# A change to a kernel

A Trainium2 kernel in raw Bass for eight cores. Each change is traced through the code before it is run; then its result is given, and at the end why.

## The inputs

From the reference program:

~~~python
kernel_name = 'mk_seq_postln_d4_jaxref_r8_7d17a3'
~~~

The reference program's inputs, by name, type and shape, before any split over the cores:

~~~text
L0_attn_x: float32 [16, 256, 128]
L0_attn_Wq: float32 [128, 128]
L0_attn_bq: float32 [128]
L0_attn_Wdown: float32 [128, 32]
L0_attn_bdown: float32 [32]
L0_attn_Wup: float32 [32, 256]
L0_attn_bup: float32 [256]
L0_attn_Wout: float32 [128, 128]
L0_attn_bout: float32 [128]
L0_ffn_wg1: float32 [128, 32]
L0_ffn_bg1: float32 [32]
L0_ffn_wg2: float32 [32, 8]
L0_ffn_w_in: float32 [8, 128, 256]
L0_ffn_w_out: float32 [8, 256, 128]
L1_attn_w_down_q: float32 [64, 128]
L1_attn_w_down_kv: float32 [64, 128]
L1_attn_w_up_q: float32 [1024, 64]
L1_attn_w_up_k: float32 [1024, 64]
L1_attn_w_up_v: float32 [1024, 64]
L1_attn_w_out: float32 [128, 1024]
L1_attn_ln_scale: float32 [128]
L1_attn_ln_bias: float32 [128]
L1_ffn_g_shared: float32 [128]
L1_ffn_W1_s: float32 [2, 128, 512]
L1_ffn_b1_s: float32 [2, 512]
L1_ffn_W2_s: float32 [2, 512, 128]
L1_ffn_b2_s: float32 [2, 128]
L1_ffn_g_routed: float32 [128]
L1_ffn_W1_r: float32 [8, 128, 512]
L1_ffn_b1_r: float32 [8, 512]
L1_ffn_W2_r: float32 [8, 512, 128]
L1_ffn_b2_r: float32 [8, 128]
L1_ffn_centroids: float32 [128, 8]
L2_attn_in_proj_w: float32 [512, 128]
L2_attn_conv_w: float32 [256, 4]
L2_attn_conv_b: float32 [256]
L2_attn_x_proj_w: float32 [40, 256]
L2_attn_dt_proj_w: float32 [256, 8]
L2_attn_dt_proj_b: float32 [256]
L2_attn_A_log: float32 [256, 16]
L2_attn_D: float32 [256]
L2_attn_out_proj_w: float32 [128, 256]
L2_ffn_shared_w1: float32 [512, 128]
L2_ffn_shared_w2: float32 [128, 512]
L2_ffn_experts_w1: float32 [8, 512, 128]
L2_ffn_experts_w2: float32 [8, 128, 512]
L2_ffn_gate_w: float32 [8, 128]
L3_attn_Wq: float32 [128, 128]
L3_attn_bq: float32 [128]
L3_attn_Wk: float32 [128, 128]
L3_attn_bk: float32 [128]
L3_attn_Wv: float32 [128, 128]
L3_attn_bv: float32 [128]
L3_attn_Wo: float32 [128, 128]
L3_attn_bo: float32 [128]
L3_ffn_w_gate: float32 [352, 128]
L3_ffn_w_up: float32 [352, 128]
L3_ffn_w_down: float32 [128, 352]
~~~

## The kernel

This version passes the check below. Parts that the changes do not touch are left out, as marked.

~~~python
from collections import namedtuple
from contextlib import ExitStack
import concourse.bass as bass
from concourse import mybir
F32, F32R, BF16 = mybir.dt.float32, mybir.dt.float32r, mybir.dt.bfloat16
ALU = mybir.AluOpType
ACT = mybir.ActivationFunctionType
AX = mybir.AxisListType
P = 128
NCORES = 8
SEQS, T, D = 16, 256, 128
S = SEQS // NCORES
NTOK = S * T
# ... lines 14 to 27 left out
        self.eng, self.sem, self.k = eng, sem, 0
# ... lines 29 to 36 left out
class Tail:
# ... lines 38 to 41 left out
        def sem(name):
            return prog.semaphore(f"{room.tag}_{name}{s}")
# ... lines 44 to 67 left out
    def act(self, act):
        act.wait_ge(self.xt_ps, 1)
        act.activation(self.prog.XH[:, self.cols], self.turn_ps, ACT.Copy).then_inc(self.xh_kept, 1)
# ... lines 71 to 75 left out
class Program:
# ... lines 77 to 163 left out
    def load_x(self, first):
        nc, I = self.nc, self.ins
# ... lines 166 to 177 left out
        def scalar(act):
            act.wait_ge(xt_loaded, 16)
            act.activation(self.XH[:], xt_in, ACT.Copy).then_inc(x_high, 1)
# ... lines 181 to 186 left out
    def head_attention(self, sb):
        nc, I, ps = self.nc, self.ins, self.ps
        H, DH, DL = 16, 8, 32
        SCALE = 1.0 / float(DH) ** 0.5
        def sem(name):
            return self.semaphore("a0_" + name)
# ... lines 193 to 209 left out
        def setup_scalar(act):
            act.wait_ge(w_loaded, 32)
            act.activation(wh[:], w_in[:], ACT.Copy)
            act.activation(uh[:], up_in[:], ACT.Copy).then_inc(split, 1)
# ... lines 214 to 218 left out
        def main(load):
# ... lines 220 to 225 left out
            bA, bB, bC, bD = ([ps[4 * s + n] for s in range(S)] for n in range(4))
# ... lines 227 to 232 left out
            by_pool = sem("pool_products_ready")
# ... lines 234 to 251 left out
            def gpsimd(pool, ahead):
# ... lines 253 to 260 left out
                qk_products(pool, s, t).then_inc(by_pool, 1)
# ... lines 262 to 268 left out
            def scalar(act, ahead):
                load.scalar(act)
                act.wait_ge(loaded, LOADED)
                for s in range(S):
                    act.wait_ge(lat_ps[s], 1)
                    act.activation(lat_h[s][:], bB[s][0:DL, 0:T], ACT.Identity, bias=vec[0:DL, 2:3]).then_inc(lat_half[s], 1)
                for s in range(S):
                    act.wait_ge(v_ps[s], 1)
                    act.activation(qkv[s][:, 2, :], bB[s][:, T:2 * T], ACT.Identity, bias=vec[:, 5:6]).then_inc(v_done[s], 1)
                for s in range(S):
                    for t in range(KC):
                        act.wait_ge(tok_ps[s], t + 1)
                        act.activation(tok[s][:, t, 0:2, :, :].rearrange("p k h d -> p (k h d)"),
                                       (bA, bC)[t][s][:, 0:2 * D], ACT.Copy).then_inc(tok_kept[s], 1)
                for s in range(S):
                    for t in range(KC):
                        act.wait_ge(vtok_ps[s], t + 1)
                        act.activation(tok[s][:, t, 2, :, :].rearrange("p h d -> p (h d)"),
                                       (bA, bC)[t][s][:, 2 * D:3 * D], ACT.Copy).then_inc(vtok_kept[s], 1)
# ... lines 288 to 292 left out
                for s in range(S):
                    act.wait_ge(ont_ps[s], 1)
                    act.activation(ot[s][:], bB[s][:, 0:T], ACT.Copy).then_inc(ont_kept[s], 1)
                for s in range(S):
                    tail[s].act(act)
            def tensor(pe, ahead):
# ... lines 299 to 302 left out
                for s in range(S):
                    xh, xl = self.XH[:, s * T:(s + 1) * T], self.XL[:, s * T:(s + 1) * T]
                    mm3(nc, bB[s][0:DL, 0:T], wh[:, 2 * D:NW], wl[:, 2 * D:NW], xh, xl).then_inc(lat_ps[s], 1)
# ... lines 306 to 309 left out
                for s in range(S):
                    pe.wait_ge(lat_split[s], 1)
                    for r, o_ in enumerate((bC[s][:, 0:T], bC[s][:, T:2 * T], bB[s][:, T:2 * T])):
# ... lines 313 to 330 left out
                for s in range(S):
                    pe.wait_ge(on_done[s], KC)
                    for t in range(KC):
                        m = nc.tensor.transpose(bB[s][:, t * P:(t + 1) * P],
# ... lines 335 to 344 left out
            def vector(dve, ahead):
# ... lines 346 to 350 left out
                for s in range(S):
                    dve.wait_ge(lat_half[s], 1)
                    v.scalar_tensor_tensor(lat_l[s][:], bB[s][0:DL, 0:T], vec[0:DL, 2:3], lat_h[s][:].bitcast(F32),
# ... lines 354 to 363 left out
                for s in range(S):
                    for t in range(KC):
                        hgd = prod[s][:, t, :].rearrange("p (h g d) -> p h g d", h=H, g=H)
                        if (s, t) == POOL_TILE:
                            dve.wait_ge(by_pool, 1)
# ... lines 369 to 396 left out
    def mixture(self, sb, router, act_fn, n_shared, ht, rms=False, biases=False, turned=True,
                high_by="scalar"):
        nc, I, ps, tag = self.nc, self.ins, self.ps, sb.tag
# ... lines 400 to 403 left out
        NB = NTOK
# ... lines 405 to 414 left out
        def sem(name):
            return self.semaphore(f"{tag}_{name}")
# ... lines 417 to 442 left out
        def setup_scalar(act):
            for e in range(EARLY):
                act.wait_ge(first_loaded[e], 16)
                act.activation(w_h[:, e, :], w_in[:, e, :], ACT.Copy).then_inc(first_high, 1)
            act.wait_ge(wr_loaded, 16 * len(loads))
            if biases:
                act.activation(b2h[:], b2[:], ACT.Copy)
            act.activation(wrh[:], wr_in[:], ACT.Copy).then_inc(wr_high, 1)
# ... lines 451 to 472 left out
        def main():
            V, ta, te, tb_, s1, s2 = (sb(n, [P, NTILE, NR]) for n in ("V", "ta", "te", "tb", "s1", "s2"))
            m1, m2 = sb("m1", [P, NTILE]), sb("m2", [P, NTILE])
            gst = sb("gst", [2 * GK, NB], F32R)
            hh, hl = sb("hh", [P, HR, NB], F32R), sb("hl", [P, HR, NB], F32R)
            gsb, tmp, acc = sb("gsb", [P, 2, NB]), sb("tmp", [P, 2, NB]), sb("acc", [P, NB])
            if router == "mlp":
                hid_r = sb("hid_r", [32, NB])
            if rms:
                st, mv, ve, rs, xn = (sb("st", [P, NTILE, 6]), sb("mv", [P, NTILE, 2]), sb("ve", [P, NTILE]),
                                      sb("rs", [P, NTILE]), sb("xn", [P, NTILE, D]))
                RH, RL = sb("RH", [P, 2, NB], F32R), sb("RL", [P, 2, NB], F32R)
# ... lines 485 to 506 left out
            def scalar_rounded(k):
                return sum(rounded_by_scalar(n) for n in range(k + 1))
            def pieces(k):
                return slice(k // 3, k // 3 + 1) if k and k % 3 == 0 else slice(0)
            def x_parts(e):
                if rms:
                    g = 0 if e < n_shared else 1
                    return RH[:, g, :], RL[:, g, :]
# ... lines 515 to 544 left out
            def scalar(act, ahead):
                def split(e):
# ... lines 547 to 550 left out
                    act.activation(w_h[:, e % WR, :], w_in[:, e % RAW, :], ACT.Copy).then_inc(w_high, 1)
# ... lines 552 to 559 left out
                if rms:
                    act.wait_ge(rnt_ps, 1)
                    for g in range(2):
                        act.activation(RH[:, g, :], ps[bG][:], ACT.Copy, scale=gains[:, g:g + 1]).then_inc(rh_done, 1)
                for k in range(NU):
# ... lines 565 to 570 left out
                    if rounded_by_scalar(k):
# ... lines 572 to 574 left out
                        act.activation(hh[:, k % HR, :], hidden, ACT.Copy).then_inc(h_high_act, 1)
                    if k == GT:
                        act.wait_ge(gt_ps, 1)
                        act.activation(gst[:], ps[bR][0:2 * GK, :], ACT.Copy).then_inc(gt_high, 1)
                    for r in range(NR):
                        if gate_at(r) == k:
# ... lines 581 to 583 left out
                            act.activation(gsb[:, r % 2, :], ps[bG][:], ACT.Copy).then_inc(gbc_kept, 1)
# ... lines 585 to 587 left out
                    if n_shared and k == n_shared * ht + LAG - 1:
# ... lines 589 to 592 left out
                        act.activation(acc[:], ps[bO[0]][:], ACT.Copy).then_inc(acc_done, 1)
# ... lines 594 to 689 left out
            def vector(dve, ahead):
# ... lines 691 to 756 left out
                def rms_low(g):
                    dve.wait_ge(rh_done, 2)
                    v.scalar_tensor_tensor(RL[:, g, :], ps[bG][:], gains[:, g:g + 1], RH[:, g, :].bitcast(F32),
# ... lines 760 to 814 left out
    def latent_attention(self, sb):
        nc, I, ps = self.nc, self.ins, self.ps
# ... lines 817 to 832 left out
        def sem(name):
            return self.semaphore("a1_" + name)
# ... lines 835 to 848 left out
        def setup_scalar(act):
            for n in range(NUP):
                act.wait_ge(up_loaded[n], 16)
                act.activation(UH[:, n, :], up_in[:, n, :], ACT.Copy).then_inc(up_high, 1)
            act.wait_ge(loaded, 80)
            act.activation(wdh[:], wd_in[:], ACT.Copy).then_inc(wd_high, 1)
# ... lines 855 to 867 left out
        def main():
# ... lines 869 to 945 left out
            def scalar(act, ahead):
                for j in range(0, RQK, HPB // HPC):
                    act.activation(KH[:, j:j + HPB // HPC, :, :].rearrange("p j u t -> p (j u) t"), sel[:], ACT.Copy)
                for i in range(S):
                    act.wait_ge(hf_done, i + 1)
                    act.activation(hh[:, i * T:(i + 1) * T], hf[:, i * T:(i + 1) * T], ACT.Copy).then_inc(hh_done, 1)
                for i in range(S):
                    act.wait_ge(c_ps, i + 1)
                    act.activation(C[:, :, i * T:(i + 1) * T], ps[bLAT[i]][:].rearrange("p (r t) -> p r t", r=2),
                                   ACT.Copy).then_inc(ch_done, 1)
# ... lines 956 to 960 left out
                def high(g, r):
# ... lines 962 to 965 left out
                    for u, rows in enumerate(HEAD_ROWS):
                        h = act.activation((QH, KH)[r][rows, g % RQK, u, :], qk[rows, m % RT, :], ACT.Copy)
                    h.then_inc(hi_done, 1)
                    if r:
                        if g >= RKC:
                            act.wait_ge(klow_done, g - RKC + 1)
                        act.activation(kc[:, g % RKC, :], qk[:, m % RT, :], ACT.Copy).then_inc(kc_done, 1)
                def turned(w):
# ... lines 974 to 978 left out
                    act.activation(ot[:, j:j + 2, :], ps[bOT[i]][:].rearrange("p (j t) -> p j t", j=2),
                                   ACT.Copy).then_inc(ot_kept, 1)
                act.wait_ge(zeroed, 2)
                for c in range(STEPS):
# ... lines 983 to 991 left out
                    if batch_at(c) is not None:
# ... lines 993 to 997 left out
                        for u, rows in enumerate(MAX_ROWS):
                            m = act.activation(QL[rows, j:j + 2, u, :], ps[bM][0:MR, 0:T].unsqueeze(1).broadcast_to([MR, 2, T]),
                                               ACT.Copy)
                        m.then_inc(nm_kept, 1)
                    for i, k, half in values_at(c):
# ... lines 1003 to 1006 left out
                        act.activation(va[:, k, half * 8:(half + 1) * 8, 0:DH], ps[bank][:].rearrange("p (h d) -> p h d", d=DH),
                                       ACT.Copy).then_inc(v_kept, 1)
# ... lines 1009 to 1168 left out
                dve.wait_ge(rs_done, 1)
                for t in range(NTILE):
                    m = v.tensor_scalar(xn[:, t * P:(t + 1) * P], self.X[:, t, :], mv[:, t, 0:1], rs[:, t:t + 1], ALU.subtract, ALU.mult)
                m.then_inc(xn_done, 1)
                dve.wait_ge(xnt_ps, 1)
                for i in range(S):
                    cols = slice(i * T, (i + 1) * T)
                    v.tensor_scalar(hf[:, cols], ps[bPRE][:, cols], ln[:, 0:1], ln[:, 1:2], ALU.mult, ALU.add).then_inc(hf_done, 1)
                for i in range(S):
                    cols = slice(i * T, (i + 1) * T)
                    dve.wait_ge(hh_done, i + 1)
                    v.tensor_tensor(hl[:, cols], hf[:, cols], hh[:, cols].bitcast(F32), ALU.subtract).then_inc(hl_done, 1)
                for i in range(S):
                    cols = slice(i * T, (i + 1) * T)
                    dve.wait_ge(ch_done, i + 1)
                    for r, rows in enumerate(LO_ROWS):
                        m = v.tensor_tensor(C[rows, r, cols], ps[bLAT[i]][rows, r * T:(r + 1) * T],
                                            C[rows, r, cols].bitcast(F32), ALU.subtract)
                    m.then_inc(cl_done, 1)
                def product(g, r):
                    m = 2 * g + r
                    dve.wait_ge(qk_ps, m + 1)
                    if m >= RT:
                        dve.wait_ge(add_done, m - RT + 1)
                    v.tensor_tensor(rt[:, m % RT, :], ps[bQK[r]][:], cs[:], ALU.mult).then_inc(rt_done, 1)
                def q_low(g):
                    dve.wait_ge(hi_done, 2 * g + 1)
                    if g == 0:
                        dve.wait_ge(zeroed, 2)
                    for u, rows in enumerate(HEAD_ROWS):
                        m = v.tensor_tensor(QL[rows, g % RQK, u, :], qk[rows, 2 * g % RT, :],
                                            QH[rows, g % RQK, u, :].bitcast(F32), ALU.subtract)
                    m.then_inc(qlow_done, 1)
                def maximum(g, u):
                    n = 2 * g + u
                    dve.wait_ge(s_ps, n + 1)
                    v.tensor_reduce(negm[:, n // HPB, :, n % HPB:n % HPB + 1], ps[bM][:].rearrange("p (t k) -> p t k", t=KC),
                                    AX.X, ALU.max, negate=True).then_inc(max_done, 1)
                def normalise(g):
                    i, j = divmod(g, NJ)
                    dve.wait_ge(pv_done, 2 * g + 2)
                    heads = ps[bPV[g % 2]][:, 0:KC * HPC * DV].rearrange("p (t u e) -> p t u e", t=KC, u=HPC)
                    if g:
                        dve.wait_ge(on_done, g)
                    v.reciprocal(rec[:], heads[:, :, :, DH]).then_inc(rec_done, 1)
                    dve.wait_ge(rec_done, g + 1)
                    if i:
                        dve.wait_ge(ot_ps, j // 2 + 1)
                    v.tensor_tensor(o[:, :, HPC * j:HPC * (j + 1), :], heads[:, :, :, 0:DH],
                                    rec[:].unsqueeze(3).broadcast_to([P, KC, HPC, DH]), ALU.mult).then_inc(on_done, 1)
                for c in range(STEPS):
                    x = c - MAX_LAG
                    if c < NG and not projected_early(c):
                        for r in range(2):
                            product(c, r)
                    if 0 <= x < NG:
                        maximum(x, 0)
                    if 1 <= c <= NG:
                        q_low(c - 1)
                    if 0 <= x < NG:
                        maximum(x, 1)
                    for n, y in enumerate(weighed_at(c)):
                        normalise(y)
                        if projected_early(c + 1):
                            product(c + 1, n)
                    if c == STATS0:
                        tail[0].dve_stats(dve, link)
                    if c == NORM0:
                        tail[0].dve_norm(dve)
                    if c == LOW0:
                        tail[0].dve_low(dve)
                    if c == NG + 1:
                        ahead(dve)
                tail[1].dve_stats(dve, link)
                tail[1].dve_norm(dve)
                tail[1].dve_low(dve)
            return Engines(sync, gpsimd, scalar, tensor, vector)
        return setup, main
    def selective_scan(self, sb):
        nc, I, ps = self.nc, self.ins, self.ps
# ... lines 1249 to 1255 stand in the diff
        w_in, wh, wl = sb("w_in", [P, 4 * P]), sb("wh", [P, 4 * P], F32R), sb("wl", [P, 4 * P], F32R)
        xp_w, dt_w, out_w = sb("xp_w", [P, NCH, P]), sb("dt_w", [P, NCH * P]), sb("out_w", [P, NCH, D])
        sel = sb("sel", [64, 2 * NST * P], F32R)
        cw, cvec, a_log, am = sb("cw", [P, NCH, KCONV]), sb("cvec", [P, NCH, 3]), sb("a_log", [P, NCH, NST]), sb("a", [P, NCH, NST])
        w_loaded, loaded, sel_loaded, w_high = (sem("weights_loaded"), sem("constants_loaded"), sem("selectors_loaded"),
                                                sem("weights_high"))
        loads = ((xp_w, "m2_xp"), (dt_w, "m2_dt"), (out_w, "m2_out"), (cw, "m2_cw"), (cvec, "m2_cvec"), (a_log, "m2_alog"))
        def setup_sync(sp):
            sp.dma_start(w_in[:], I["m2_w"]).then_inc(w_loaded, 16)
            for dst, src in loads:
                sp.dma_start(dst[:], I[src]).then_inc(loaded, 16)
        def setup_scalar(act):
            act.wait_ge(w_loaded, 16)
            act.activation(wh[:], w_in[:], ACT.Copy).then_inc(w_high, 1)
        def setup_gpsimd(pool):
            pool.dma_start(sel[:], I["m2_sel"]).then_inc(sel_loaded, 16)
            pool.wait_ge(w_high, 1)
            pool.tensor_tensor(wl[:], w_in[:], wh[:].bitcast(F32), ALU.subtract)
            pool.wait_ge(loaded, 16 * len(loads))
            pool.wait_ge(sel_loaded, 16)
        setup = Engines(setup_sync, setup_gpsimd, setup_scalar, idle, idle)
        def main():
            sz, xt, delta, dx, cv = (sb(n, [P, NCH, NB]) for n in ("sz", "xt", "delta", "dx", "cv"))
# ... lines 1279 to 1288 stand in the diff
            dbl_ps, dt_kept, bc_kept, bc_low, dp_ps = (sem("bcdt_ready"), sem("dt_kept"), sem("bc_high"), sem("bc_low"),
                                                       sem("dt_ready"))
            ab_done, en_done, rl_done, lw_done, dx_done = (sem("abs_done"), sem("exp_done"), sem("relu_done"), sem("ln_done"),
                                                           sem("delta_ready"))
# ... lines 1293 to 1298 stand in the diff
                ahead(sp)
# ... lines 1300 to 1306 stand in the diff
                        pool.wait_ge(sum_done, q - RC + 1)
                    pool.tensor_tensor(hc[:, q % RC, :], h[:, q % RH, :], cs[:, n % 2, :], ALU.mult).then_inc(hc_done, 1)
                for s in range(S):
                    tail[s].pool(pool)
            def scalar(act, ahead):
                for k in range(NCH):
                    act.wait_ge(xz_ps, NCH + k + 1)
                    act.activation(sz[:, k, :], ps[bZ[k]][:], ACT.Silu).then_inc(sz_done, 1)
                for k in range(NCH):
                    act.wait_ge(conv_done, k + 1)
                    act.activation(xt[:, k, :], cv[:, k, :], ACT.Silu, bias=cvec[:, k, 0:1]).then_inc(xt_done, 1)
                act.wait_ge(dbl_ps, 1)
                act.activation(dbl[DT, :], ps[bDBL][DT, :], ACT.Copy).then_inc(dt_kept, 1)
                act.activation(bc[0:32, :], ps[bDBL][0:32, :], ACT.Copy)
                act.activation(bc_hi[32:64, :], ps[bDBL][32:64, :], ACT.Copy).then_inc(bc_kept, 1)
                act.activation(am[:, 0, :], a_log[:, 0, :], ACT.Exp)
                ahead(act)
                for k in range(NCH):
                    act.wait_ge(dp_ps, k + 1)
                    act.activation(ab[:, k, :], ps[bDP[k]][:], ACT.Abs, bias=cvec[:, k, 1:2]).then_inc(ab_done, 1)
                for k in range(NCH):
                    act.wait_ge(ab_done, k + 1)
                    act.activation(en[:, k, :], ab[:, k, :], ACT.Exp, scale=-1.0).then_inc(en_done, 1)
                for k in range(NCH):
                    act.activation(rl[:, k, :], ps[bDP[k]][:], ACT.Relu, bias=cvec[:, k, 1:2]).then_inc(rl_done, 1)
                for k in range(NCH):
                    act.wait_ge(en_done, k + 1)
                    act.activation(lw[:, k, :], en[:, k, :], ACT.Ln, bias=1.0).then_inc(lw_done, 1)
                act.activation(am[:, 1, :], a_log[:, 1, :], ACT.Exp).then_inc(a_exp, 1)
                act.wait_ge(a_neg, 1)
                for q in range(NQ):
                    n, k = divmod(q, NCH)
                    if q < NCH:
                        act.wait_ge(dx_done, k + 1)
                    if q >= RA:
                        act.wait_ge(h_done, q - RA + 1)
                    act.activation(after_first(dA[q % RA]), after_first(delta[:, k, :]), ACT.Exp,
                                   scale=am[:, k, n:n + 1]).then_inc(dA_done, 1)
                    if k == 0:
                        act.wait_ge(c_ps, n + 1)
# ... lines 1347 to 1352 stand in the diff
                for bank, k in ((bX[0], 0), (bX[1], 1), (bZ[0], 2), (bZ[1], 3)):
                    s = slice(k * P, (k + 1) * P)
                    mm3(nc, ps[bank][:], wh[:, s], wl[:, s], self.XH[:], self.XL[:]).then_inc(xz_ps, 1)
                ahead(pe)
                for k in range(NCH):
                    pe.wait_ge(xt_done, k + 1)
                    m = nc.tensor.matmul(ps[bDBL][:], xp_w[:, k, :], xt[:, k, :], start=(k == 0), stop=(k == NCH - 1))
                m.then_inc(dbl_ps, 1)
                pe.wait_ge(dt_kept, 1)
                for k in range(NCH):
                    nc.tensor.matmul(ps[bDP[k]][:], dt_w[DT, k * P:(k + 1) * P], dbl[DT, :], start=True,
                                     stop=True).then_inc(dp_ps, 1)
# ... lines 1365 to 1371 stand in the diff
                    if n >= 2:
                        pe.wait_ge(c_kept, n - 1)
                    nc.tensor.matmul(ps[bC[n % 2]][:], sel[:, (NST + n) * P:(NST + n + 1) * P], bc[:], start=True,
                                     stop=True).then_inc(c_ps, 1)
                broadcast(0)
                broadcast(1)
                pe.wait_ge(sz_done, NCH)
                for q in range(NQ):
                    n, k = divmod(q, NCH)
                    if k == 0 and n + 2 < NST:
                        broadcast(n + 2)
                    pe.wait_ge(hc_done, q + 1)
                    nc.tensor.matmul(ps[bY[k]][:], self.idF[:], hc[:, q % RC, :], start=(n == 0),
                                     stop=(n == NST - 1)).then_inc(sum_done, 1)
                for s in range(S):
                    pe.wait_ge(y_done, s + 1)
                    for t in range(KC):
                        for k in range(NCH):
                            m = nc.tensor.matmul(tail[s].out_ps[:, t * P:(t + 1) * P],
                                                 y[:, k, s * T + t * P:s * T + (t + 1) * P], out_w[:, k, :],
                                                 start=(k == 0), stop=(k == NCH - 1))
                    m.then_inc(tail[s].y_ps, 1)
                for s in range(S):
                    tail[s].pe(pe)
            def vector(dve, ahead):
                v = nc.vector
                link = Chain(dve, chain)
                for k in range(NCH):
                    dve.wait_ge(xz_ps, k + 1)
                    src, dst = (t.rearrange("p (s t) -> p s t", s=S) for t in (ps[bX[k]][:], cv[:, k, :]))
                    link(v.tensor_scalar(dst, src, cw[:, k, KCONV - 1:KCONV], None, ALU.mult))
                    for back in range(1, KCONV):
                        w = cw[:, k, KCONV - 1 - back:KCONV - back]
                        m = v.scalar_tensor_tensor(dst[:, :, back:], src[:, :, 0:T - back], w, dst[:, :, back:], ALU.mult, ALU.add)
                        if back < KCONV - 1:
                            link(m)
                    m.then_inc(conv_done, 1)
                ahead(dve)
                dve.wait_ge(bc_kept, 1)
                v.tensor_tensor(bc[32:64, :], ps[bDBL][32:64, :], bc_hi[32:64, :].bitcast(F32), ALU.subtract).then_inc(bc_low, 1)
                for k in range(NCH):
                    dve.wait_ge(en_done, k + 1)
                    v.tensor_scalar(one[:, k, :], en[:, k, :], 1.0, 1.0, ALU.add, ALU.subtract).then_inc(one_done, 1)
                for k in range(NCH):
                    dve.wait_ge(rl_done, k + 1)
                    v.tensor_tensor(rl[:, k, :], rl[:, k, :], en[:, k, :], ALU.add).then_inc(sp_step, 1)
                for k in range(NCH):
                    dve.wait_ge(one_done, k + 1)
                    dve.wait_ge(sp_step, k + 1)
                    v.tensor_tensor(rl[:, k, :], rl[:, k, :], one[:, k, :], ALU.subtract).then_inc(sp_step, 1)
                for k in range(NCH):
                    dve.wait_ge(lw_done, k + 1)
                    dve.wait_ge(sp_step, NCH + k + 1)
                    v.tensor_tensor(delta[:, k, :], rl[:, k, :], lw[:, k, :], ALU.add).then_inc(delta_done, 1)
                for k in range(NCH):
                    dve.wait_ge(delta_done, k + 1)
                    v.tensor_tensor(dx[:, k, :], delta[:, k, :], xt[:, k, :], ALU.mult).then_inc(dx_done, 1)
                    if k == 0:
                        dve.wait_ge(rl_done, NCH)
                        for bank in dA:
                            v.memset(bank[:, 0:NB:T], 0.0)
                        dve.wait_ge(a_exp, 1)
                        v.tensor_scalar(am[:], am[:], -1.0, None, ALU.mult).then_inc(a_neg, 1)
                def inputs(q):
                    n, k = divmod(q, NCH)
                    if q < NCH:
                        dve.wait_ge(dx_done, k + 1)
                    dve.wait_ge(b_ps, n + 1)
                    if q >= RD:
                        dve.wait_ge(h_done, q - RD + 1)
# ... lines 1442 to 1450 stand in the diff
                    v.tensor_tensor_scan(h[:, q % RH, :], dA[q % RA], dbu[:, q % RD, :], 0.0, ALU.mult, ALU.add).then_inc(h_done, 1)
                dve.wait_ge(sum_done, NQ)
                for s in range(S):
                    cols = slice(s * T, (s + 1) * T)
                    for k in range(NCH):
                        m = v.scalar_tensor_tensor(y[:, k, cols], xt[:, k, cols], cvec[:, k, 2:3], ps[bY[k]][:, cols],
                                                   ALU.mult, ALU.add)
                    link(m)
                    v.tensor_tensor(y[:, :, cols], y[:, :, cols], sz[:, :, cols], ALU.mult).then_inc(y_done, 1)
                for s in range(S):
                    tail[s].dve_stats(dve, link)
                for s in range(S):
                    tail[s].dve_norm(dve)
                for s in range(S):
                    tail[s].dve_low(dve)
            return Engines(sync, gpsimd, scalar, tensor, vector)
        return setup, main
    def window_attention(self, sb):
        nc, I, ps = self.nc, self.ins, self.ps
        W, H = 3, 16
        DH = D // H
        SCALE = 1.0 / 8.0 ** 0.5
        PAST = -1e30
        def sem(name):
            return self.semaphore("a3_" + name)
        def both(make, name, *a):
            return [make(f"{name}{s}", *a) for s in range(S)]
        w_in = sb("w_in", [P, 3 * D])
        wh, wl = sb("wh", [P, 3 * D], F32R), sb("wl", [P, 3 * D], F32R)
        wo, bo, one_row = sb("wo", [P, D]), sb("bo", [1, D]), sb("one_row", [1, P])
        vec, heads = sb("vec", [P, 3]), sb("heads", [P, P])
        kp, vp = both(sb, "kp", [P, W - 1 + T]), both(sb, "vp", [P, W - 1 + T])
        w_loaded, loaded, w_high = sem("weights_loaded"), sem("constants_loaded"), sem("weights_high")
        def setup_sync(sp):
            sp.dma_start(w_in[:], I["a3_w"]).then_inc(w_loaded, 16)
            rest = ((wo, "a3_wo"), (bo, "a3_bo"), (vec, "a3_vec"), (heads, "a3_heads"), (one_row, "one_row"))
            for dst, src in rest:
                sp.dma_start(dst[:], I[src]).then_inc(loaded, 16)
            sp.wait_ge(loaded, 16 * len(rest))
        def setup_scalar(act):
            act.wait_ge(w_loaded, 16)
            act.activation(wh[:], w_in[:], ACT.Copy).then_inc(w_high, 1)
        def setup_gpsimd(pool):
            for s in range(S):
                pool.memset(kp[s][:, 0:W - 1], 0.0)
                pool.memset(vp[s][:, 0:W - 1], 0.0)
            pool.wait_ge(w_high, 1)
            pool.tensor_tensor(wl[:], w_in[:], wh[:].bitcast(F32), ALU.subtract)
        setup = Engines(setup_sync, setup_gpsimd, setup_scalar, idle, idle)
        def main():
            q = both(sb, "q", [P, T])
            prod, e, pv = both(sb, "prod", [P, W, T]), both(sb, "e", [P, W, T]), both(sb, "pv", [P, W, T])
            m, den, o, on = (both(sb, n, [P, T]) for n in ("m", "den", "o", "on"))
            rec, recw = both(sb, "rec", [P, KC, H]), both(sb, "recw", [P, KC, H, DH])
            bA, bB, bC, bD = [ps[0], ps[4]], [ps[1], ps[5]], [ps[2], ps[6]], [ps[3], ps[7]]
            tail = [Tail(self, sb, s, bB[s][:, T:2 * T], None) for s in range(S)]
            qk_ps, v_ps, qk_kept, v_kept = both(sem, "qk_ready"), both(sem, "v_ready"), both(sem, "qk_kept"), both(sem, "v_kept")
            prod_done, prod2_done, s_ps, shifted = (both(sem, "products"), both(sem, "products2"), both(sem, "scores_ready"),
                                                    both(sem, "shifted"))
            exp_done, pv_done, on_done = both(sem, "exp_done"), both(sem, "pv_products"), both(sem, "normalised")
            den_done, dent_ps, inverted, rec_done, rec_ps = (both(sem, "sums_ready"), both(sem, "sumsT_ready"),
                                                             both(sem, "sums_inverted"), both(sem, "inverses_widened"),
                                                             both(sem, "inversesT_ready"))
            pv0_done, o_done = both(sem, "pv_products0"), both(sem, "heads_ready")
            chain = sem("dve_chain")
            def sync(sp, ahead):
                ahead(sp)
            def gpsimd(pool, ahead):
                for s in range(S):
                    pool.wait_ge(qk_kept[s], 1)
                    pool.tensor_tensor(prod[s][:, 2, :], q[s][:], kp[s][:, 0:T], ALU.mult).then_inc(prod2_done[s], 1)
                for s in range(S):
                    pool.wait_ge(exp_done[s], 1)
                    pool.wait_ge(v_kept[s], 1)
                    pool.tensor_tensor(pv[s][:, 2, :], e[s][:, 2, :], vp[s][:, 0:T], ALU.mult)
                    pool.tensor_tensor(pv[s][:, 1, :], e[s][:, 1, :], vp[s][:, 1:T + 1], ALU.mult).then_inc(pv_done[s], 1)
                for s in range(S):
                    tail[s].pool(pool)
                ahead(pool)
            def scalar(act, ahead):
# ... lines 1531 to 1534 left out
                for s in range(S):
                    act.wait_ge(v_ps[s], 1)
                    act.activation(vp[s][:, W - 1:], bB[s][:, 0:T], ACT.Identity, bias=vec[:, 2:3]).then_inc(v_kept[s], 1)
# ... lines 1538 to 1541 left out
            def tensor(pe, ahead):
# ... lines 1543 to 1547 left out
                for s in range(S):
                    xh, xl = self.XH[:, s * T:(s + 1) * T], self.XL[:, s * T:(s + 1) * T]
                    mm3(nc, bB[s][:, 0:T], wh[:, 2 * D:], wl[:, 2 * D:], xh, xl).then_inc(v_ps[s], 1)
# ... lines 1551 to 1568 left out
                for s in range(S):
                    pe.wait_ge(on_done[s], 1)
                    for t in range(KC):
                        out = bB[s][:, T + t * P:T + (t + 1) * P]
# ... lines 1573 to 1617 left out
    def fp4_mlp(self, sb):
        nc, I, ps = self.nc, self.ins, self.ps
        BL = 16
        NI = 352
        NCH = (NI + P - 1) // P
# ... lines 1623 to 1630 left out
        def sem(name):
            return self.semaphore("f3_" + name)
# ... lines 1633 to 1718 left out
        def main():
# ... lines 1720 to 1728 left out
            xqt_ps, xqt_kept, gu_ps, silu_done, h_done = (both(sem, "xqT_ready"), both(sem, "xqT_kept"), both(sem, "gate_up_ready"),
                                                         both(sem, "silu_done"), both(sem, "h_done"))
# ... lines 1731 to 1747 left out
            def scalar(act, ahead):
# ... lines 1749 to 1751 left out
                act.activation(wg[:], ps[1][:, 0:NIP], ACT.Copy)
                act.activation(wu[:], ps[2][:, 0:NIP], ACT.Copy)
                act.activation(wd[:], ps[3][:, 0:NIP].rearrange("p (c d) -> p c d", c=NCH), ACT.Copy).then_inc(w_kept, 1)
                def input_turned(s):
                    act.wait_ge(xqt_ps[s], 1)
                    act.activation(xqt[s][:], bank[s][0][:, 0:T], ACT.Copy).then_inc(xqt_kept[s], 1)
# ... lines 1758 to 1766 left out
                for s in range(S):
                    act.wait_ge(ss_done[s], 1)
                    act.wait_ge(h_done[s], 1)
                    sign(act, s, h[s][:], NH, sign_done)
                for s in range(S):
                    act.wait_ge(hqt_ps[s], 1)
                    act.activation(hqt[s][:, 0:2, :], bank[s][0][:].rearrange("p (c t) -> p c t", c=2), ACT.Copy)
                    act.activation(hqt[s][:, 2, :], bank[s][1][:, 0:T], ACT.Copy).then_inc(hqt_kept[s], 1)
# ... lines 1775 to 1812 left out
            def vector(dve, ahead):
# ... lines 1814 to 1830 left out
                for s in range(S):
# ... lines 1832 to 1834 left out
                    m.then_inc(h_done[s], 1)
                for s in range(S):
                    dve.wait_ge(h_done[s], 1)
# ... lines 1838 to 1940 left out
def kernel(**inputs):
# ... lines 1942 to 1944 left out
    weights = layout_weights(inputs)
    x = np.asarray(inputs["L0_attn_x"]).reshape(NCORES, NTOK, D)
# ... lines 1947 to 1954 left out
~~~

## The check

Each version is built for the chip and then run in the instruction-level simulator with its race detector on. The run must end, and the outputs must be finite and agree with the reference within bounds. A version can fail by a data race, a semaphore race, a deadlock, NaN or inf, wrong values, a read of memory that it has not written, or a refusal by the build. The simulator fills memory that was never written with NaN and refuses most reads of bytes that still belong to an earlier tile.

## Change 1, to the kernel above

~~~diff
--- before.py
+++ after.py
@@ -1249,7 +1249,7 @@
         NST, KCONV, NCH = 16, 4, 2
         NB = NTOK
         NQ = NST * NCH
-        RA, RD, RH, RC = 2, 3, 4, 3
+        RA, RD, RH, RC = 2, 4, 4, 3
         DT = slice(64, 96)
         def sem(name):
             return self.semaphore("m2_" + name)
@@ -1279,10 +1279,17 @@
             bc, bc_hi, dbl = sb("bc", [64, NB], F32R), sb("bc_hi", [64, NB], F32R), sb("dbl", [P, NB])
             ab, en, rl, one, lw = (sb(n, [P, NCH, NB]) for n in ("abs", "en", "relu", "one", "log"))
             dbu, h, hc, cs = (sb(n, [P, k, NB]) for n, k in (("dbu", RD), ("h", RH), ("hc", RC), ("cs", 2)))
+            bs = sb("bs", [P, NB])
             y = sb("gated", [P, NCH, NB])
             bX, bZ, bDBL, bDP, bB, bC, bY = (4, 7), (5, 6), 0, (4, 7), (0, 1), (2, 3), (5, 6)
             tail = [Tail(self, sb, s, ps[bank][:, 0:T], ps[bank][:, T:2 * T]) for s, bank in zip(range(S), (7, 4))]
             dA = [ps[bank][:] for bank in bDP]
+            def input_by_pool(q):
+                return q % (2 * NCH) == 2 * NCH - 1
+            def inputs_by_vector(q):
+                return sum(not input_by_pool(n) for n in range(q))
+            def inputs_by_pool(q):
+                return q - inputs_by_vector(q)
             def after_first(t):
                 return t.rearrange("p (s t) -> p s t", s=S)[:, :, 1:]
             xz_ps, sz_done, conv_done, xt_done = sem("xz_ready"), sem("z_silu"), sem("conv_done"), sem("x_silu")
@@ -1293,6 +1300,7 @@
             b_ps, c_ps, c_kept = sem("b_broadcast"), sem("c_broadcast"), sem("c_kept")
             dA_done, dbu_done, h_done, hc_done, sum_done = (sem("decay_ready"), sem("input_ready"), sem("state_ready"),
                                                            sem("readout_ready"), sem("readout_summed"))
+            b_kept, dbu_pool = sem("b_kept"), sem("input_by_pool")
             one_done, sp_step, delta_done = sem("one_plus_exp"), sem("softplus_step"), sem("softplus_done")
             y_done, chain, a_exp, a_neg = sem("gated_ready"), sem("dve_chain"), sem("a_exp"), sem("a_negated")
             def sync(sp, ahead):
@@ -1300,7 +1308,12 @@
             def gpsimd(pool, ahead):
                 ahead(pool)
                 for q in range(NQ):
-                    n = q // NCH
+                    n, ahead_q = q // NCH, q + 2
+                    if ahead_q < NQ and input_by_pool(ahead_q):
+                        pool.wait_ge(b_kept, inputs_by_pool(ahead_q) + 1)
+                        if ahead_q >= RD:
+                            pool.wait_ge(h_done, ahead_q - RD + 1)
+                        pool.tensor_tensor(dbu[:, ahead_q % RD, :], dx[:, ahead_q % NCH, :], bs[:], ALU.mult).then_inc(dbu_pool, 1)
                     pool.wait_ge(h_done, q + 1)
                     pool.wait_ge(c_kept, n + 1)
                     if q >= RC:
@@ -1347,6 +1360,12 @@
                         if n >= 2:
                             act.wait_ge(hc_done, 2 * n - 2)
                         act.activation(cs[:, n % 2, :], ps[bC[n % 2]][:], ACT.Copy).then_inc(c_kept, 1)
+                    by_pool = q + 1
+                    if k == 0 and input_by_pool(by_pool):
+                        act.wait_ge(b_ps, n + 1)
+                        if inputs_by_pool(by_pool):
+                            act.wait_ge(dbu_pool, inputs_by_pool(by_pool))
+                        act.activation(bs[:], ps[bB[n % 2]][:], ACT.Copy).then_inc(b_kept, 1)
                 for s in range(S):
                     tail[s].act(act)
             def tensor(pe, ahead):
@@ -1365,7 +1384,9 @@
                 pe.wait_ge(bc_low, 1)
                 def broadcast(n):
                     if n >= 2:
-                        pe.wait_ge(dbu_done, 2 * n - 2)
+                        pe.wait_ge(dbu_done, inputs_by_vector(2 * n - 2))
+                        if inputs_by_pool(2 * n - 2):
+                            pe.wait_ge(b_kept, inputs_by_pool(2 * n - 2))
                     elif n == 1:
                         pe.wait_ge(bc_kept, 1)
                     nc.tensor.matmul(ps[bB[n % 2]][:], sel[:, n * P:(n + 1) * P], bc[:], start=True, stop=True).then_inc(b_ps, 1)
@@ -1442,9 +1463,12 @@
                     v.tensor_tensor(dbu[:, q % RD, :], dx[:, k, :], ps[bB[n % 2]][:], ALU.mult).then_inc(dbu_done, 1)
                 inputs(0)
                 for q in range(NQ):
-                    if q + 1 < NQ:
+                    if q + 1 < NQ and not input_by_pool(q + 1):
                         inputs(q + 1)
-                    dve.wait_ge(dbu_done, q + 1)
+                    if input_by_pool(q):
+                        dve.wait_ge(dbu_pool, inputs_by_pool(q + 1))
+                    else:
+                        dve.wait_ge(dbu_done, inputs_by_vector(q + 1))
                     dve.wait_ge(dA_done, q + 1)
                     if q >= RH:
                         dve.wait_ge(hc_done, q - RH + 1)
~~~

### Trace

1. The hunks, in order.
   - `RA, RD, RH, RC = 2, 4, 4, 3`: `dbu` goes from three slots to four.
   - New buffer `bs` [P, NB]; helpers `input_by_pool`, `inputs_by_vector`, `inputs_by_pool`.
   - New semaphores `b_kept` and `dbu_pool`.
   - GpSimd: a product `dx * bs` into `dbu`, two trips ahead.
   - ScalarE: a copy of `ps[bB[n % 2]]` into `bs`.
   - TensorE `broadcast`: its wait for bank reuse is split over `dbu_done` and `b_kept`.
   - VectorE: skips `inputs` for some q and chooses its wait before the scan.

2. Counts. NST = 16 and NCH = 2, so NQ = 32. `q % 4 == 3` gives q = 3, 7, ..., 31: eight GpSimd products, all with k = 1 and n odd. `inputs_by_vector(4)` is 3, `inputs_by_pool(4)` is 1, `inputs_by_vector(6)` is 5 and `inputs_by_vector(32)` is 24. VectorE increments `dbu_done` 24 times.

3. `dbu` slots. GpSimd writes `dbu[:, ahead_q % RD, :]`, always slot 3. Does product 7 overwrite slot 3 before scan 3 has read it? At q = 5 the pool waits for `h_done` >= 7 - 4 + 1 = 4, which scan 3 raises. Product 31 waits for 28, raised by scan 27. VectorE uses slots 0 to 2: `inputs(4)` waits for `h_done` >= 1, raised by scan 0, the earlier reader of slot 0. This is sound.

4. GpSimd operands. Both inputs and the output are SBUF, so there is no PSUM access by this engine. Who writes `bs` before the first read? The ScalarE copy, through `b_kept` >= 1. Is `dx[:, 1, :]` ordered? ScalarE at q = 1 passed `act.wait_ge(dx_done, k + 1)` with value 2 before its copy at q = 2, and `b_kept` carries that order to the pool. The read is ordered.

5. Rewriting `bs`. ScalarE at q = 2 has `inputs_by_pool(3)` = 0 and needs no wait. At q = 6 it waits for `dbu_pool` >= 1, so product 3 has finished reading. At q = 30 it waits for `dbu_pool` >= 7. One engine raises each new semaphore, in program order, so the waits have no ambiguous increments.

6. Bank reuse by TensorE. `broadcast(2)` rewrites bank 0 after `dbu_done` >= 2, which covers q = 0 and 1. `broadcast(3)` rewrites bank 1: `dbu_done` >= 3 covers q = 0, 1, 2 and `b_kept` >= 1 covers the ScalarE copy. `broadcast(5)` waits for `inputs_by_vector(8)` = 6 and `b_kept` >= 2. `broadcast(15)` waits for `inputs_by_vector(28)` = 21 and `b_kept` >= 7. All readers of the old contents are covered.

7. Deadlock, first trip. The pool at q = 1 stalls on `b_kept` >= 1. ScalarE at q = 2 needs `h_done` >= 1, `c_ps` >= 2 and `b_ps` >= 2, all supplied by scan 0 and the first two broadcasts. No readout 1 is needed, so it proceeds.

8. Deadlock, middle trip. The pool at q = 5 needs `b_kept` >= 2, from ScalarE at q = 6. That needs `h_done` >= 5, `hc_done` >= 4, `c_ps` >= 4 and `dbu_pool` >= 1. The pool has already done readouts 0 to 4 and product 3. Scan 4 needs only `hc_done` >= 1. `broadcast(3)` is issued by TensorE at q = 2, after `hc_done` >= 2. Scan 7 needs `dbu_pool` >= 2, issued before readout 5, and RH asks it for `hc_done` >= 4. No cycle appears.

9. Deadlock, last trip. At q = 29 the pool wants `b_kept` >= 8; ScalarE at q = 30 wants `h_done` >= 29, `hc_done` >= 28 and `c_ps` >= 16. These precede q = 29 on the pool. The loop ends.

10. VectorE waits. At q = 3 it issues `inputs(4)` and then waits for `dbu_pool` >= `inputs_by_pool(4)` = 1. At q = 4 it waits for `dbu_done` >= `inputs_by_vector(5)` = 4, raised by the product for q = 4. At q = 31 it waits for `dbu_pool` >= 8. The scan reads the right slot each time, and values are the same product from a copied broadcast.

11. PSUM engines on bank 1. For n odd, VectorE's `inputs(4m + 2)` reads `ps[bB[1]][:]`, and the new `act.activation(bs[:], ps[bB[n % 2]][:], ACT.Copy)` reads the same bank on all partitions. Is one ordered after the other? For n = 1, VectorE issues `inputs(2)` after scan 0. ScalarE at q = 2 has waited for `h_done` >= 1, which is scan 0 itself and comes before `inputs(2)`. It also waits for `c_ps` >= 2 and `b_ps` >= 2, and broadcasts 0 and 1 wait for no `dbu_done`. Nothing there implies `dbu_done` >= 3.

12. The other direction: does VectorE wait for the copy before `inputs(2)`? Its waits are `b_ps` >= 2 and earlier scans; `dbu_pool` >= 1 comes only at q = 3. For n = 3 the pair is `inputs(6)`, after scan 4, against a copy gated by `h_done` >= 5, also scan 4, with `hc_done` >= 4 and `dbu_pool` >= 1. Again neither side waits on the other.

13. Does a pair of reads count? The Trainium skill's PSUM page says two engines on one bank and quadrant collide, ScalarE read with VectorE read included, and colliding readers mostly get wrong data. Before the change VectorE alone read banks 0 and 1 in this loop.

14. Likely timing. ScalarE runs the exponential and the `cs` copy before the `bs` copy, while `inputs(4m + 2)` can start at once after scan 4m. The reads may well not overlap in time. That is duration, not a semaphore order, so step 11 stands as an unordered pair.

15. Space. `bs` and the extra `dbu` slot add 2 KiB each per partition; the total cannot be formed from the printed lines.

16. Weighing. Slots, counts, values and progress hold. The one fault is the unordered ScalarE and VectorE reads of bank 1, in each of eight groups. A detector that judges by semaphore order should report a bank conflict; one that judges only by actual overlap may let it pass. The forecast is the bank conflict, with real doubt.

Verdict before the run: it fails with a data race (chance of passing: 42 in 100).

### Result

The version failed with a data race.

~~~text
PsumBankConflict: PSUM bank conflict (core 0): Activation READ(bank1) and the earlier DVE READ(bank1) both use PSUM bank 1, partitions 0-31, and nothing orders them: the earlier instruction is DVE instruction #479 and engine Activation is only synchronized with DVE instructions through #478.
Prior Instruction I-4314 : DVE TensorTensor wait:S[m2_b_broadcast]>=2 out=[dt.float32@m2_dbu_set+1024:[[2048, 128], [1, 512]]] in=[dt.float32@m2_dx_set:[[1024, 128], [1, 512]], dt.float32@bank1_set:[[512, 128], [1, 512]]] op=AluOpType.mult  update:S[m2_input_ready]++1
Current Instruction I-3946 : ACT Activation wait:S[m2_b_broadcast]>=2 out=[dt.float32@m2_bs_set:[[512, 128], [1, 512]]] in=[dt.float32@bank1_set:[[512, 128], [1, 512]], 0, 1, 0] func=ActivationFunctionType.Copy  update:S[m2_b_kept]++1
~~~

## Trying a fix

Step 11 found it. DVE #479 writes `dbu` at +1024, slot 2, so it is `inputs(2)`; the ACT copy into `bs`, with b_broadcast >= 2, reaches only #478. The copy needs `dbu_done` >= `inputs_by_vector(by_pool)`, 3 for the first group, in all eight groups.

~~~diff
--- before.py
+++ after.py
@@ -1363,4 +1363,5 @@
                     by_pool = q + 1
                     if k == 0 and input_by_pool(by_pool):
+                        act.wait_ge(dbu_done, inputs_by_vector(by_pool))
                         act.wait_ge(b_ps, n + 1)
                         if inputs_by_pool(by_pool):
~~~

The copy now follows `inputs(q)` on its bank, and the next VectorE read there follows a broadcast that waits for `b_kept`. Counts run 3, 6, ..., 24. VectorE issues `inputs(4m + 2)` before scan 4m + 1, needing decays only through 4m, which ScalarE has already made, so no cycle appears. No space is added; a fault hidden later in the kernel is the remaining risk. Chance of passing: 92 in 100.

The patched version passed the check.

The run confirms that the one added wait orders the copy after the VectorE product and that no deadlock, count or space fault follows; the patched version was not run on a chip. This cures the fault and keeps the change whole. It gives up only the overlap of the two bank 1 reads, the fault itself. A `b_kept` wait on VectorE before `inputs(4m + 2)` is an untested other place.

## Why change 1 failed

The deciding rule is the simulator's, and the Trainium skill's PSUM page agrees: two engines on one bank and quadrant must be ordered, two reads included. Before the change VectorE alone read banks 0 and 1 in this loop, and TensorE rewrote them only after waiting on `dbu_done`.

By that page, a chip would be harmed whenever the two reads overlap: colliding readers mostly get wrong data, and the run ends with status 1004.

The trace in hindsight. The forecast was right. Steps 11 and 12 decided it, and step 13 supplied the rule for two reads. One false phrase, in step 8: "Scan 4 needs only `hc_done` >= 1"; the printed code also asks for `dbu_done` >= 4 and `dA_done` >= 5, which makes no cycle. The first result settles the doubt of steps 14 and 16: the detector judged the pair by semaphore order. Space, left open in step 15, did not stop the build. The patched version passed with slots, counts and progress as steps 3 to 10 traced them, apart from the added wait.

To carry over. When a change gives a second engine an access to a PSUM bank that another engine already uses on the same 32-partition quadrant, check that semaphore waits, direct or through other engines, order the two accesses, two reads included; a shared wait on the writer does not order two reads.
